# A change to a kernel

A Trainium2 kernel in raw Bass for eight cores. Each change is traced through the code before it is run; then its result is given, and at the end why.

## The inputs

From the reference program:

~~~python
kernel_name = 'mk_adj_resnorm_d1_adj_r2_98479e'
_drawn_inputs = setup_inputs
def setup_inputs(seed: int=0):
    np.random.seed(seed)
    _w = jnp.asarray
    def _rec_inputs():
        import jax
        import jax.numpy as jnp
        _gk = jax.random.key(seed)
        x = 7.22e-05 + 1 * jax.random.normal(jax.random.fold_in(_gk, 1), (128, 64, 256), jnp.float32)
        _a = jax.random.bernoulli(jax.random.fold_in(_gk, 2), 0.125, (64, 64))
        adj = _a.astype(jnp.int32)
        return (x, adj)
    x, adj = _rec_inputs()
    def _L0_gnn_setup():
        import jax, jax.numpy as jnp
        import numpy as np
        LEAKY_ALPHA = 0.01
        NEG_INF = -1000000000.0
        LN_EPS = 1e-05
        def _gat_heads(x, adj, W, a):
            O = W.shape[-1]
            Wh = jnp.einsum('bnf,hfo->bhno', x, W)
            f1 = jnp.einsum('bhno,ho->bhn', Wh, a[:, :O])
            f2 = jnp.einsum('bhno,ho->bhn', Wh, a[:, O:])
            e = f1[:, :, :, None] + f2[:, :, None, :]
            e = jnp.where(e > 0, e, LEAKY_ALPHA * e)
            e = jnp.where(adj[None, None] > 0, e, NEG_INF)
            attn = jax.nn.softmax(e, axis=-1)
            return jnp.einsum('bhnm,bhmo->bhno', attn, Wh)
        key = jax.random.key(seed)
        ks = jax.random.split(key, 10)
        B, N, F_in, F_hid, H, F_out, D_ff = (8, 1024, 256, 256, 4, 256, 256)
        s = 0.05
        return {'enc_inputs': jax.random.normal(ks[0], (B, N, F_in), jnp.float32), 'adj': jax.random.randint(ks[1], (N, N), 0, 2, jnp.int32), 'W_heads': jax.random.normal(ks[2], (H, F_in, F_hid), jnp.float32) * s, 'a_heads': jax.random.normal(ks[3], (H, 2 * F_hid), jnp.float32) * s, 'W_out': jax.random.normal(ks[4], (H * F_hid, F_out), jnp.float32) * s, 'a_out': jax.random.normal(ks[5], (2 * F_out,), jnp.float32) * s, 'w1': jax.random.normal(ks[6], (F_out, D_ff), jnp.float32) * s, 'b1': jnp.zeros((D_ff,), jnp.float32), 'w2': jax.random.normal(ks[7], (D_ff, F_out), jnp.float32) * s, 'b2': jnp.zeros((F_out,), jnp.float32), 'ln_gamma': jnp.ones((F_out,), jnp.float32), 'ln_beta': jnp.zeros((F_out,), jnp.float32)}
    _L0_gnn_all = _L0_gnn_setup()
    _L0_gnn_in = {k: v for k, v in _L0_gnn_all.items() if k in ('W_heads', 'a_heads', 'W_out', 'a_out', 'w1', 'b1', 'w2', 'b2', 'ln_gamma', 'ln_beta')}
    del _L0_gnn_all
    return {'x': x, 'adj': adj, 'L0_gnn_W_heads': _L0_gnn_in['W_heads'], 'L0_gnn_a_heads': _L0_gnn_in['a_heads'], 'L0_gnn_W_out': _L0_gnn_in['W_out'], 'L0_gnn_a_out': _L0_gnn_in['a_out'], 'L0_gnn_w1': _L0_gnn_in['w1'], 'L0_gnn_b1': _L0_gnn_in['b1'], 'L0_gnn_w2': _L0_gnn_in['w2'], 'L0_gnn_b2': _L0_gnn_in['b2'], 'L0_gnn_ln_gamma': _L0_gnn_in['ln_gamma'], 'L0_gnn_ln_beta': _L0_gnn_in['ln_beta']}
def setup_inputs(seed=0):
    import zlib
    import numpy as np
    out = dict(_drawn_inputs(seed))
    spreads = {'L0_gnn_b1': (0.0, 0.1),
     'L0_gnn_b2': (0.0, 0.1),
     'L0_gnn_ln_gamma': (1.0, 0.2),
     'L0_gnn_ln_beta': (0.0, 0.1)}
    factors = {}
    for name, (base, spread) in spreads.items():
        noise = np.random.default_rng([zlib.crc32(name.encode()), seed]).standard_normal(out[name].shape)
        drawn = base * np.exp(spread * noise) if base else spread * noise
        out[name] = jnp.asarray(drawn.astype(out[name].dtype))
    for name, factor in factors.items():
        out[name] = (out[name] * factor).astype(out[name].dtype)
    return out
~~~

## The kernel

This version passes the check below. Parts that the changes do not touch are left out, as marked.

~~~python
from contextlib import ExitStack
import concourse.bass as bass
from concourse import mybir
F32 = mybir.dt.float32
F32R = mybir.dt.float32r
BF16 = mybir.dt.bfloat16
ALU = mybir.AluOpType
ACT = mybir.ActivationFunctionType
X = mybir.AxisListType.X
CORES = 8
P = 128
T = 2
# ... lines 13 to 15 left out
S_STEPS, N_STEPS = 3, 2
UNITS = ((0, 1), (1, 1), (2, 2), (4, 2), (6, 2))
UNIT_BANKS = (6, 4, 5, 6, 6)
POOL_SPREADS, POOL_SHIFTS = (3, 4), (3,)
# ... lines 20 to 27 stand in the diff
    OT = O // P
    KT = HD * OT
    TILES = B * N // P
    ROWS = T * P
    J = T * HD
    WC = O + 2
    assert 2 * N == P and FT == OT == 2 and HD == 4 and TILES == CHUNKS * T and G == T * P // N
    with ExitStack() as ctx:
        def sb(name, shape, dt=F32):
            return ctx.enter_context(nc.sbuf_tensor(name, [P] + shape, dt))[:]
        def sem(name):
# ... lines 39 to 50 stand in the diff
        Wo_hi, Wo_lo = sb("Wo_hi", [KT, WC], F32R), sb("Wo_lo", [KT, WC], F32R)
        w12_sb = sb("w12_sb", [2, OT, O])
        w1_sb, w2_sb = w12_sb[:, 0], w12_sb[:, 1]
        score_w = sb("score_w", [FT, HD * 2])
        place_x = sb("place_x", [B, F])
        x_sb = place_x
        o_full = place_x.rearrange("p b f -> p (b f)")[:, 0:TILES * O].rearrange("p (t o) -> p t o", o=O)
        o_b2 = place_x.rearrange("p b f -> p (b f)")[:, TILES * O:].rearrange("p (t o) -> p t o", o=O)
        place_xT = sb("place_xT", [CHUNKS, FT, ROWS])
# ... lines 60 to 68 stand in the diff
        Wo_raw, wh_all = place_Wo[:, 0:KT * O].rearrange("p (k o) -> p k o", o=O), place_Wo.rearrange("p (t w) -> p t w", w=WC)
        xr = sb("xr", [TILES, O])
        x_hi, x_lo = sb("x_hi", [2, G, F], F32R), sb("x_lo", [2, G, F], F32R)
        f12 = sb("f12", [TILES, HD, 2])
# ... lines 73 to 80 left out
        att2, att2T = sb("att2", [TILES, P]), sb("att2T", [TILES, P])
        spare = sb("spare", [1])
        st1, mv1, ve1, rs1 = sb("st1", [TILES, 6]), sb("mv1", [TILES, 2]), sb("ve1", [TILES]), sb("rs1", [TILES])
        st2, mv2, ve2, rs2 = sb("st2", [TILES, 6]), sb("mv2", [TILES, 2]), sb("ve2", [TILES]), sb("rs2", [TILES])
# ... lines 85 to 98 stand in the diff
        f_done, f_out, s_done, sm1, exp1 = (sem(n) for n in ("f_done", "f_out", "s_done", "sm1", "exp1"))
        diag_ready, shifted = ([sem(n + "_v"), sem(n + "_p")] for n in ("diag_ready", "shifted"))
        scaled = sem("scaled")
        pt_done, pt_hi, pt_lo = sem("pt_done"), sem("pt_hi"), sem("pt_lo")
        y_done, y_hi_s, y_lo_s = sem("y_done"), sem("y_hi_s"), sem("y_lo_s")
        h_done, h_exp, h_min, h_elu, h_hi_s, h_lo_s = (sem(n) for n in ("h_done", "h_exp", "h_min", "h_elu", "h_hi_s", "h_lo_s"))
        w_done, w_out = [sem(f"w_done{t}") for t in range(T)], [sem(f"w_out{t}") for t in range(T)]
        diag2_ready, s2_done, exp2, z2_ready, pt2_done, pt2_out = (sem(n) for n in ("diag2_ready", "s2_done", "exp2", "z2_ready", "pt2_done", "pt2_out"))
        sm2, ln1, ln2 = ([sem(f"{n}_{j}") for j in range(len(RUNS))] for n in ("sm2", "ln1", "ln2"))
        o_done, o_exp, o_min, o_elu, ob_done, ot_done, ot_out = (sem(n) for n in ("o_done", "o_exp", "o_min", "o_elu", "ob_done", "ot_done", "ot_out"))
        h1_done, h1_relu, ff_done, xb_done, y_ready, stored = (sem(n) for n in ("h1_done", "h1_relu", "ff_done", "xb_done", "y_ready", "stored"))
        inv1_done, inv2_done, nm1 = (sem(n) for n in ("inv1_done", "inv2_done", "nm1"))
# ... lines 111 to 141 left out
        def y_psum(t):
            return ps[:, 2 * t:2 * t + 2].rearrange("p f (h n) -> p (f h) n", n=P)
        block = ctx.enter_context(nc.Block())
        @block.sync
# ... lines 146 to 174 stand in the diff
                sp.wait_ge(y_ready, j + 1)
                sp.dma_start(out[:, run_tiles(j)], xr[:, run_tiles(j)]).then_inc(stored, 16)
            sp.wait_ge(stored, 16 * len(RUNS))
        @block.gpsimd
        def _(pool):
# ... lines 180 to 184 left out
            def w_low(h):
                pool.wait_ge(wsplit_hi, h + 1)
                g_.tensor_sub(W_lo[:, h], W_raw[:, h], W_hi[:, h].bitcast(F32)).then_inc(wsplit_lo, 1)
            def wo_low(i):
                pool.wait_ge(wosplit_hi, i + 1)
                k = slice(i * OT, (i + 1) * OT)
                g_.tensor_sub(Wo_lo[:, k, 0:O], Wo_raw[:, k], Wo_hi[:, k, 0:O].bitcast(F32)).then_inc(wosplit_lo, 1)
# ... lines 192 to 195 left out
            def x_low(c):
                pool.wait_ge(xsplit_hi, split_count(c))
                if c >= 2:
                    pool.wait_ge(y_done, FT * T * (c - 1))
                g_.tensor_sub(x_lo[:, c % 2], x_sb[:, c * G:(c + 1) * G], x_hi[:, c % 2].bitcast(F32)).then_inc(xsplit_lo, 1)
            def spread_late_f2(u):
                pool.wait_ge(f_out, min(UNITS[u][0] // T + 1, len(TERM_COPIES)))
                pool.wait_ge(s_done, u - 1)
                g_.tensor_mul(*spread_operands(u)).then_inc(diag_ready[1], 1)
# ... lines 205 to 208 left out
            def h_low(c, h):
                pool.wait_ge(h_hi_s, HD * c + h + 1)
                if c:
                    for t in range(T):
                        pool.wait_ge(w_done[t], c)
                g_.tensor_sub(h_lo[:, h], h_full[:, h], h_hi[:, h].bitcast(F32)).then_inc(h_lo_s, 1)
            def add_b2(j):
# ... lines 216 to 219 left out
                pool.wait_ge(xsplit_lo, split_count(CHUNKS // 2 + (r.stop - 1) * O // (G * F)))
                g_.tensor_add(o_b2[:, r], o_full[:, r], b2_sb.unsqueeze(1).broadcast_to([P, RUNS[j][1], O])).then_inc(ob_done, 1)
            def add_beta():
                pool.wait_ge(s_xr, 16)
                g_.tensor_add(xr, xr, beta_sb.unsqueeze(1).broadcast_to([P, TILES, O])).then_inc(xb_done, 1)
            def inverse_1(j):
                pool.wait_ge(ln1[j], 4)
                r = run_tiles(j)
                g_.tensor_tensor(rs1[:, r], ve1[:, r], half[:, r], ALU.pow).then_inc(inv1_done, 1)
            def inverse_2(j):
                pool.wait_ge(ln2[j], 3)
                r = run_tiles(j)
                g_.tensor_tensor(rs2[:, r], ve2[:, r], half[:, r], ALU.pow).then_inc(inv2_done, 1)
            w_low(0)
            w_low(1)
# ... lines 235 to 269 stand in the diff
            add_b2(2)
# ... lines 271 to 278 stand in the diff
            inverse_2(3)
            inverse_2(4)
        @block.scalar
        def _(act):
# ... lines 283 to 285 left out
            def w_high(h):
                act.wait_ge(s_w[h], 16)
                copy(W_hi[:, h], W_raw[:, h]).then_inc(wsplit_hi, 1)
            def wo_high(i):
                if i == 0:
                    act.wait_ge(s_wo, 16)
# ... lines 292 to 298 stand in the diff
                b = slice(2 * t, 2 * t + 2)
                copy(x_hi[:, 0, b], x_sb[:, b]).then_inc(xsplit_hi, 1)
            def x_high(c):
                act.wait_ge(s_x[c], 16)
                if c >= 2:
                    act.wait_ge(y_done, FT * T * (c - 1))
                copy(x_hi[:, c % 2], x_sb[:, c * G:(c + 1) * G]).then_inc(xsplit_hi, 1)
            def exp_1(u):
                act.wait_ge(*count_of(u, POOL_SHIFTS, shifted))
                e = heads_of(e1_all, u)
                s_.activation(e, e, ACT.Exp).then_inc(exp1, 1)
            def pt_high(u):
# ... lines 311 to 324 left out
            def h_exps(c, h):
                act.wait_ge(h_done, HD * c + h + 1)
                if c:
                    act.wait_ge(h_lo_s, HD * (c - 1) + h + 1)
                s_.activation(h_full[:, h], ps[:, h], ACT.Exp).then_inc(h_exp, 1)
            def h_ramp(c, h):
                act.wait_ge(h_exp, HD * c + h + 1)
                s_.activation(h_full[:, h], h_full[:, h], ACT.Relu, bias=ones[:, 0:1], scale=-1.0).then_inc(h_min, 1)
            def h_high(c, h):
                act.wait_ge(h_elu, HD * c + h + 1)
                if c:
                    for t in range(T):
                        act.wait_ge(w_done[t], c)
                copy(h_hi[:, h], h_full[:, h]).then_inc(h_hi_s, 1)
            def w_copy(c, t):
                act.wait_ge(w_done[t], c + 1)
                if c == 0:
                    act.wait_ge(wosplit_lo, HD)
                copy(wh_all[:, c * T + t], ps[:, 4 + t, 0:WC]).then_inc(w_out[t], 1)
            def exp_2(j):
# ... lines 345 to 351 left out
            def pt2_copy(j):
                act.wait_ge(pt2_done, j + 1)
                copy(att2T[:, run_tiles(j)].rearrange("p t n -> p (t n)"), ps[:, RUN_BANKS[j], 0:RUNS[j][1] * P]).then_inc(pt2_out, 1)
            def o_exps(j):
# ... lines 356 to 361 left out
            def ot_copy(j):
                act.wait_ge(ot_done, j + 1)
                copy(oT[:, run_tiles(j)].rearrange("p t i n -> p (t i n)"), ps[:, RUN_BANKS[j], 0:RUNS[j][1] * O]).then_inc(ot_out, 1)
            def relu(j):
                act.wait_ge(h1_done, j + 1)
                n = RUNS[j][1] * P
                for ft in range(FT):
# ... lines 369 to 488 stand in the diff
        @block.vector
        def _(dve):
            v_ = nc.vector
            def setup():
                v_.memset(block_ones, 0.0).then_inc(s_const_v, 1)
# ... lines 494 to 496 left out
                v_.memset(block_ones[0:N, 0:N], 1.0)
                v_.memset(block_ones[N:P, N:P], 1.0).then_inc(s_const_v, 1)
                dve.wait_ge(s_const, 2)
                v_.tensor_copy(ident_b, ident)
# ... lines 501 to 507 stand in the diff
            def score_weights_v(h):
                dve.wait_ge(s_w[h], 16)
                dve.wait_ge(arow_done, h + 1)
                if h:
                    dve.wait_ge(scorew_out, h)
                for ft in range(FT):
                    for w in range(2):
                        last = v_.tensor_tensor_reduce(out=diag[:, ft, w * O:(w + 1) * O], in0=W_raw[:, h, ft], in1=ps[:, h, w * O:(w + 1) * O],
# ... lines 516 to 525 stand in the diff
                              Wo_hi[:, :, O:WC].bitcast(F32)).then_inc(wocols_lo, 1)
            def f_copy(part):
                c, k = TERM_COPIES[part]
                dve.wait_ge(f_done, c + k)
                v_.tensor_copy(f12[:, c * T:(c + k) * T].rearrange("p t h w -> p (t h w)"),
                               ps[:, TERM_BANKS[c], TERM_COLS[c]:TERM_COLS[c] + k * T * HD * 2]).then_inc(f_out, 1)
            def spread_f2(u):
                dve.wait_ge(f_out, min(UNITS[u][0] // T + 1, len(TERM_COPIES)))
                if u >= 2:
                    dve.wait_ge(s_done, u - 1)
                v_.tensor_mul(*spread_operands(u)).then_inc(diag_ready[0], 1)
            def scores_1(u):
                k, e = UNITS[u][1] * HD, heads_of(e1_all, u)
                psum = ps[:, UNIT_BANKS[u], 0:k * N].rearrange("p (j m) -> p j m", m=N)
                dve.wait_ge(s_done, u + 1)
                v_.tensor_add(e, psum, f_of(u, 0).unsqueeze(2).broadcast_to([P, k, N])).then_inc(sm1, 1)
            def shift_1(u):
# ... lines 543 to 550 left out
            def softmax_1(u):
# ... lines 552 to 558 left out
            def pt_low(u):
                for odd in range(2):
                    dve.wait_ge(pt_hi, 2 * u + odd + 1)
                    v_.tensor_sub(att_part(u, 1, odd), att_psum(u, odd), att_part(u, 0, odd).bitcast(F32)).then_inc(pt_lo, 1)
# ... lines 563 to 569 left out
            def h_finish(c, h):
                dve.wait_ge(h_min, HD * c + h + 1)
                v_.scalar_tensor_tensor(h_full[:, h], h_full[:, h], -1.0, ps[:, h], ALU.mult, ALU.max).then_inc(h_elu, 1)
# ... lines 573 to 594 left out
            def o_finish(j):
# ... lines 596 to 599 left out
                for i, t in enumerate(range(r.start, r.stop)):
                    last = v_.scalar_tensor_tensor(o_full[:, t], ps[:, RUN_BANKS[j], i * O:(i + 1) * O], rz2[:, t:t + 1], o_full[:, t],
# ... lines 602 to 630 left out
            def gamma_1(j):
                r = run_tiles(j)
                dve.wait_ge(ln1[j], 4)
                for t in range(r.start, r.stop):
                    last = v_.scalar_tensor_tensor(z_all[:, t], ffn_sum(j)(t), mv1[:, t, 0:1], gamma_sb, ALU.subtract, ALU.mult)
                last.then_inc(ln1[j], 1)
            def residual_1(j):
# ... lines 638 to 641 left out
                for t in range(r.start, r.stop):
                    last = v_.scalar_tensor_tensor(xr[:, t], z_all[:, t], rs1[:, t:t + 1], xr[:, t], ALU.mult, ALU.add)
                last.then_inc(ln1[j], 1)
            def stats_2(j):
                dve.wait_ge(ln1[j], 6)
                statistics(j, ln2[j], 0, lambda t: xr[:, t], st2, mv2, ve2)
            def norm_2(j):
                r = run_tiles(j)
                dve.wait_ge(inv2_done, j + 1)
                for t in range(r.start, r.stop):
                    last = v_.tensor_scalar(xr[:, t], xr[:, t], mv2[:, t, 0:1], rs2[:, t:t + 1], ALU.subtract, ALU.mult)
                last.then_inc(y_ready, 1)
            setup()
# ... lines 655 to 753 stand in the diff
            gamma_1(4)
# ... lines 755 to 760 stand in the diff
        def _(pe):
            mm = nc.tensor.matmul
            def three(place, pairs, first=True, last=True):
                n = len(pairs)
                for i, ((a_hi, a_lo), (b_hi, b_lo)) in enumerate(pairs):
                    mm(place, a_hi, b_hi, start=first and i == 0, stop=False)
                    mm(place, a_hi, b_lo, start=False, stop=False)
                    ins = mm(place, a_lo, b_hi, start=False, stop=last and i == n - 1)
                return ins
# ... lines 770 to 791 stand in the diff
                    for ft in range(FT):
# ... lines 793 to 806 stand in the diff
                    pe.wait_ge(s_const_v, 3)
                    pe.wait_ge(s_mask, 1)
                if unit_before(u) is not None:
                    pe.wait_ge(pt_lo, 2 * (unit_before(u) + 1))
# ... lines 811 to 813 left out
                mm(place, block_ones, diag[:, u % 2, 0:place.shape[1]], start=False, stop=True).then_inc(s_done, 1)
            def att_transpose(u):
                pe.wait_ge(scaled, u + 1)
                att = heads_of(e1_all, u).rearrange("p (k h) m -> p k (h m)", h=2)
                for k in range(att.shape[1]):
                    ins = nc.tensor.transpose(ps[:, UNIT_BANKS[u], k * P:(k + 1) * P], att[:, k], ident)
                ins.then_inc(pt_done, 1)
            def attend(c, t, ft):
# ... lines 822 to 825 left out
                for b in range(2):
                    n = slice(b * N, (b + 1) * N)
                    place = ps[:, 2 * t + ft].rearrange("p (h n) -> p h n", n=P)[:, :, n]
                    for i, xs in enumerate((x_hi, x_lo)):
                        ins = mm(place, xs[:, c % 2, 2 * t + b, ft * P:(ft + 1) * P], att1T[:, (c * T + t) % (2 * T), :, n], start=i == 0, stop=i == 1)
                ins.then_inc(y_done, 1)
            def head(c, h):
# ... lines 833 to 836 left out
                for ot in range(OT):
                    o = slice(ot * P, (ot + 1) * P)
                    ins = three(ps[:, h, ot * ROWS:(ot + 1) * ROWS],
# ... lines 840 to 869 left out
            def att2_transpose(j):
                r = run_tiles(j)
                pe.wait_ge(exp2, j + 1)
                for i, t in enumerate(range(r.start, r.stop)):
                    ins = nc.tensor.transpose(ps[:, RUN_BANKS[j], i * P:(i + 1) * P], att2[:, t], ident)
                ins.then_inc(pt2_done, 1)
            def attend_2(j):
                r = run_tiles(j)
                pe.wait_ge(pt2_out, j + 1)
                for i, t in enumerate(range(r.start, r.stop)):
                    ins = mm(ps[:, RUN_BANKS[j], i * O:(i + 1) * O], att2T[:, t], wh_all[:, t, 0:O], start=True, stop=True)
                ins.then_inc(o_done, 1)
            def out_transpose(j):
                r = run_tiles(j)
                pe.wait_ge(o_elu, j + 1)
                for i, t in enumerate(range(r.start, r.stop)):
                    for ot in range(OT):
                        k = i * O + ot * P
                        ins = nc.tensor.transpose(ps[:, RUN_BANKS[j], k:k + P], o_full[:, t, ot * P:(ot + 1) * P], ident)
                ins.then_inc(ot_done, 1)
            def ffn_in(j):
# ... lines 891 to 894 left out
                for ft in range(FT):
                    for ot in range(OT):
                        ins = mm(ps[:, RUN_BANKS[j], ft * n:(ft + 1) * n], w1_sb[:, ot, ft * P:(ft + 1) * P], oT[:, r, ot],
                                 start=ot == 0, stop=ot == OT - 1)
                ins.then_inc(h1_done, 1)
            def ffn_add(j):
                pe.wait_ge(ob_done, j + 1)
                pe.wait_ge(h1_relu, j + 1)
                mm(ps[:, RUN_BANKS[j], 0:O], ident, o_b2[:, RUNS[j][0]], start=True, stop=False)
            def ffn_out(j):
                r = run_tiles(j)
                pe.wait_ge(h1_relu, j + 1)
                for i, t in enumerate(range(r.start, r.stop)):
                    for ft in range(FT):
# ... lines 909 to 1029 stand in the diff
def kernel(**inputs):
    import numpy as _np
    import concourse.bacc as _bacc
    from concourse import mybir as _mybir
    from concourse.bass_utils import run_bass_kernel_spmd as _run
    def laid(a):
        return _np.ascontiguousarray(a)
    g = {k.replace("L0_gnn_", ""): _np.asarray(a) for k, a in inputs.items()}
    x, W, W_out = g["x"], g["W_heads"], g["W_out"]
    B, N, F = x.shape
    share = B // CORES
    tiles = share * N // P
# ... lines 1042 to 1059 stand in the diff
    for c in range(CORES):
        own = x[c * share:(c + 1) * share]
        rows = own.reshape(tiles, P, F)
        per_core.append(dict(
            in_x_nodes=laid(_np.concatenate([own.reshape(tiles // T, -1, N, F).transpose(0, 2, 1, 3)] * 2, axis=1)),
            in_x_cols=laid(rows.reshape(tiles // T, T * P, FT, P).transpose(0, 3, 2, 1)),
# ... lines 1066 to 1072 stand in the diff
        args.append(nc.dram_tensor("in_" + name, a.shape, _mybir.dt.from_np(a.dtype), kind="ExternalInput").ap())
    args.append(nc.dram_tensor("out_0", (P, tiles, F), _mybir.dt.float32, kind="ExternalOutput").ap())
    build(nc, *args)
    results = _run(nc, per_core, core_ids=list(range(CORES))).results
    return _np.concatenate([results[c]["out_0"].transpose(1, 0, 2).reshape(share, N, F) for c in range(CORES)], axis=0)
~~~

## The check

Each version is built for the chip and then run in the instruction-level simulator with its race detector on. The run must end, and the outputs must be finite and agree with the reference within bounds. A version can fail by a data race, a semaphore race, a deadlock, NaN or inf, wrong values, a read of memory that it has not written, or a refusal by the build. The simulator fills memory that was never written with NaN and refuses most reads of bytes that still belong to an earlier tile.

## Change 1, to the kernel above

~~~diff
--- before.py
+++ after.py
@@ -20,8 +20,7 @@
 RUNS = ((0, 2), (2, 2), (4, 2), (6, 1), (7, 1))
 RUN_BANKS = (7, 7, 6, 0, 7)
 SUM_ON_PE = (False, False, False, True, True)
-VH = 2
-def build(nc, x_nodes, x_cols, x_rows, adj2, W, W_t, W_out, W_out_t, w12, small, a_row, rows3, out):
+def build(nc, x_nodes, x_cols, x_rows, table, W, W_out, W_out_t, w12, a_row, rows3, out):
     CHUNKS, N2, G, F = x_nodes.shape
     HD, _, FT, O = W.shape
     N, B = N2 // 2, CHUNKS * G
@@ -39,12 +38,12 @@
             return ctx.enter_context(nc.semaphore(name))
         ident, ident_b, ident64 = sb("ident", [P]), sb("ident_b", [P], BF16), sb("ident64", [N])
         block_ones, ones = sb("block_ones", [P]), sb("ones", [1])
-        adj_sb, mask64, mask_b = sb("adj_sb", [N], mybir.dt.int32), sb("mask64", [N]), sb("mask_b", [J, N], BF16)
-        small_sb = sb("small_sb", [HD * OT * 2 + OT * 2 + FT])
-        a_sb = small_sb[:, 0:HD * OT * 2].rearrange("p (h i w) -> p h i w", h=HD, i=OT)
-        ao_sb = small_sb[:, HD * OT * 2:HD * OT * 2 + OT * 2].rearrange("p (i w) -> p i w", i=OT)
-        b1_sb = small_sb[:, HD * OT * 2 + OT * 2:]
-        a_row_sb = sb("a_row_sb", [VH, 2, O])[0:1]
+        mask64, mask_b = sb("mask64", [N]), sb("mask_b", [J, N], BF16)
+        table_sb = sb("table_sb", [N + OT * 2 + FT], mybir.dt.int32)
+        adj_sb, small_sb = table_sb[:, 0:N], table_sb[:, N:].bitcast(F32)
+        ao_sb = small_sb[:, 0:OT * 2].rearrange("p (i w) -> p i w", i=OT)
+        b1_sb = small_sb[:, OT * 2:]
+        a_row_sb = sb("a_row_sb", [HD, 2, O])[0:1]
         rows3_sb = sb("rows3_sb", [3, O])
         b2_sb, gamma_sb, beta_sb = rows3_sb[:, 0], rows3_sb[:, 1], rows3_sb[:, 2]
         W_hi, W_lo = sb("W_hi", [HD, FT, O], F32R), sb("W_lo", [HD, FT, O], F32R)
@@ -60,9 +59,7 @@
         xT, oT = place_xT, place_xT.rearrange("p c f r -> p (c f r)").rearrange("p (t i n) -> p t i n", i=OT, n=P)
         place_W = sb("place_W", [HD, FT, O])
         W_raw, h1 = place_W, place_W.rearrange("p h f o -> p (h f o)").rearrange("p (t i n) -> p t i n", i=FT, n=P)
-        place_Wt = sb("place_Wt", [TILES * HD * N])
-        Wt_sb = place_Wt[:, 0:(HD - VH) * OT * F].rearrange("p (h i f) -> p h i f", i=OT, f=F)
-        e1_all = place_Wt.rearrange("p (j m) -> p j m", m=N)
+        e1_all = sb("e1_all", [TILES * HD, N])
         place_Wot = sb("place_Wot", [OT, KT * P])
         Wot_sb, z_all = place_Wot, place_Wot.rearrange("p i k -> p (i k)").rearrange("p (t o) -> p t o", o=O)
         place_Wo = sb("place_Wo", [KT * WC])
@@ -85,14 +82,13 @@
         half = sb("half", [TILES])
         ps = ctx.enter_context(nc.psum_tensor("ps", [P, 8, 512], F32))[:]
         BOOT, WO_COLS = 7, 64
-        TERM_BANKS, TERM_COLS, TERM_COPIES = (7, 5, 7, 7), (0, 0, 128, 144), ((0, 1), (1, 1), (2, 2))
-        s_small, s_arow, s_adj, s_rows3, s_wot, s_wo, s_w12, s_xr = (sem("load_" + n) for n in ("small", "a_row", "adj", "rows3", "wot", "wo", "w12", "xr"))
-        s_wt = [sem(f"load_wt{i}") for i in range(HD - VH)]
+        TERM_BANKS, TERM_COLS, TERM_COPIES = (7, 5, 6, 6), (0, 0, 0, 16), ((0, 1), (1, 1), (2, 2))
+        s_table, s_arow, s_rows3, s_wot, s_wo, s_w12, s_xr = (sem("load_" + n) for n in ("table", "a_row", "rows3", "wot", "wo", "w12", "xr"))
         s_w = [sem(f"load_w{i}") for i in range(HD)]
         s_xt = [sem(f"load_xt{c}") for c in range(CHUNKS)]
         s_x = [sem(f"load_x{c}") for c in range(CHUNKS)]
         s_const, s_const_v, s_mask = sem("const"), sem("const_v"), sem("mask")
-        arow_done, scorew_done, scorew_out = sem("arow_done"), sem("scorew_done"), sem("scorew_out")
+        arow_done, scorew_out = sem("arow_done"), sem("scorew_out")
         wocols_done, wocols_hi, wocols_lo = sem("wocols_done"), sem("wocols_hi"), sem("wocols_lo")
         wsplit_hi, wsplit_lo, wosplit_hi, wosplit_lo = sem("wsplit_hi"), sem("wsplit_lo"), sem("wosplit_hi"), sem("wosplit_lo")
         xsplit_hi, xsplit_lo = sem("xsplit_hi"), sem("xsplit_lo")
@@ -146,29 +142,25 @@
         def _(sp):
             def load_w(h):
                 sp.dma_start(W_raw[:, h], W[h]).then_inc(s_w[h], 16)
-            def load_wt(h):
-                sp.dma_start(Wt_sb[:, h], W_t[h]).then_inc(s_wt[h], 16)
             def load_xt(c):
                 sp.dma_start(xT[:, c], x_cols[c]).then_inc(s_xt[c], 16)
             def load_x(c):
                 sp.dma_start(x_sb[:, c * G:(c + 1) * G], x_nodes[c]).then_inc(s_x[c], 16)
             load_w(0)
-            load_wt(0)
             load_w(1)
-            load_wt(1)
             load_xt(0)
+            load_x(0)
             load_xt(1)
+            load_w(2)
+            load_w(3)
             sp.dma_start(Wot_sb, W_out_t).then_inc(s_wot, 16)
-            load_x(0)
+            sp.dma_start(Wo_raw, W_out).then_inc(s_wo, 16)
+            load_x(1)
+            load_xt(2)
             load_xt(3)
-            load_w(2)
-            load_xt(2)
-            load_x(1)
-            load_w(3)
-            sp.dma_start(Wo_raw, W_out).then_inc(s_wo, 16)
             load_x(2)
+            sp.dma_start(w12_sb, w12).then_inc(s_w12, 16)
             sp.dma_start(rows3_sb, rows3).then_inc(s_rows3, 16)
-            sp.dma_start(w12_sb, w12).then_inc(s_w12, 16)
             load_x(3)
             sp.dma_start(xr, x_rows).then_inc(s_xr, 16)
             for j in range(len(RUNS)):
@@ -235,35 +227,35 @@
             x_low_first(0)
             x_low_first(1)
             w_low(2)
+            w_low(3)
+            x_low(1)
             spread_late_f2(3)
-            x_low(1)
-            w_low(3)
+            spread_late_f2(4)
+            wo_low(0)
+            wo_low(1)
+            wo_low(2)
+            wo_low(3)
             h_low(0, 0)
-            wo_low(0)
+            h_low(0, 1)
             less_max(3)
-            wo_low(1)
-            h_low(0, 1)
-            wo_low(2)
             h_low(0, 2)
-            wo_low(3)
             h_low(0, 3)
-            spread_late_f2(4)
+            add_beta()
             x_low(2)
+            x_low(3)
             h_low(1, 0)
             h_low(1, 1)
             h_low(1, 2)
             h_low(1, 3)
-            x_low(3)
-            add_beta()
             add_b2(0)
             h_low(2, 0)
             h_low(2, 1)
             h_low(2, 2)
+            h_low(2, 3)
             inverse_1(0)
-            h_low(2, 3)
+            inverse_2(0)
             add_b2(1)
             h_low(3, 0)
-            inverse_2(0)
             h_low(3, 1)
             h_low(3, 2)
             h_low(3, 3)
@@ -271,8 +263,8 @@
             inverse_1(1)
             inverse_2(1)
             add_b2(3)
+            inverse_1(2)
             add_b2(4)
-            inverse_1(2)
             inverse_2(2)
             inverse_1(3)
             inverse_1(4)
@@ -292,7 +284,7 @@
                 k = slice(i * OT, (i + 1) * OT)
                 copy(Wo_hi[:, k, 0:O], Wo_raw[:, k]).then_inc(wosplit_hi, 1)
             def wo_columns_high():
-                act.wait_ge(wocols_done, 1)
+                act.wait_ge(wocols_done, KT)
                 copy(Wo_hi[:, :, O:WC], ps[:, BOOT, WO_COLS:WO_COLS + KT * 2].rearrange("p (k w) -> p k w", w=2)).then_inc(wocols_hi, 1)
             def x_high_first(t):
                 act.wait_ge(s_x[0], 16)
@@ -369,120 +361,119 @@
                     last = s_.activation(h1[:, run_tiles(j), ft], ps[:, RUN_BANKS[j], ft * n:(ft + 1) * n], ACT.Relu, bias=b1_sb[:, ft:ft + 1])
                 last.then_inc(h1_relu, 1)
             act.dma_start(a_row_sb, a_row).then_inc(s_arow, 16)
-            act.dma_start(adj_sb, adj2).then_inc(s_adj, 16)
-            act.dma_start(small_sb, small).then_inc(s_small, 16)
+            act.dma_start(table_sb, table).then_inc(s_table, 16)
             w_high(0)
             w_high(1)
+            x_high_first(0)
+            x_high_first(1)
             exp_1(0)
             exp_1(1)
-            x_high_first(0)
-            x_high_first(1)
-            wo_columns_high()
+            w_high(2)
             pt_high(0)
+            w_high(3)
             pt_high(1)
-            w_high(2)
             first_y_high(0, 0)
             first_y_high(0, 1)
             first_y_high(1, 0)
             first_y_high(1, 1)
+            wo_columns_high()
+            exp_1(2)
+            wo_high(0)
+            wo_high(1)
             x_high(1)
+            wo_high(2)
+            wo_high(3)
             h_exps(0, 0)
             h_ramp(0, 0)
-            exp_1(2)
-            w_high(3)
             h_exps(0, 1)
+            h_ramp(0, 1)
             h_high(0, 0)
-            h_ramp(0, 1)
+            pt_high(2)
+            h_high(0, 1)
             h_exps(0, 2)
-            wo_high(0)
-            wo_high(1)
+            h_exps(0, 3)
             h_ramp(0, 2)
-            h_high(0, 1)
-            pt_high(2)
-            h_exps(0, 3)
             h_ramp(0, 3)
+            h_high(0, 2)
             exp_1(3)
-            wo_high(2)
-            wo_high(3)
-            h_high(0, 2)
+            h_high(0, 3)
             y_high(1, 0)
             y_high(1, 1)
-            h_high(0, 3)
+            x_high(2)
+            x_high(3)
+            w_copy(0, 0)
+            w_copy(0, 1)
             pt_high(3)
-            x_high(2)
             h_exps(1, 0)
             h_ramp(1, 0)
             h_exps(1, 1)
-            w_copy(0, 1)
             h_ramp(1, 1)
-            w_copy(0, 0)
+            exp_2(0)
             h_high(1, 0)
+            h_exps(1, 2)
             h_high(1, 1)
-            x_high(3)
-            h_exps(1, 2)
             h_ramp(1, 2)
-            exp_2(0)
+            pt2_copy(0)
             h_exps(1, 3)
             h_ramp(1, 3)
+            h_high(1, 2)
             exp_1(4)
-            h_high(1, 2)
-            pt2_copy(0)
             h_high(1, 3)
             y_high(2, 0)
             y_high(2, 1)
             o_exps(0)
+            w_copy(1, 1)
+            pt_high(4)
+            w_copy(1, 0)
             h_exps(2, 0)
-            w_copy(1, 0)
+            h_ramp(2, 0)
             ot_copy(0)
-            pt_high(4)
-            h_ramp(2, 0)
             h_exps(2, 1)
-            w_copy(1, 1)
             h_ramp(2, 1)
+            h_exps(2, 2)
+            h_ramp(2, 2)
+            relu(0)
             h_high(2, 0)
-            h_exps(2, 2)
-            relu(0)
-            h_high(2, 1)
-            h_ramp(2, 2)
             h_exps(2, 3)
             h_ramp(2, 3)
+            h_high(2, 1)
             h_high(2, 2)
             h_high(2, 3)
             y_high(3, 0)
             y_high(3, 1)
             exp_2(1)
+            w_copy(2, 1)
             pt2_copy(1)
             w_copy(2, 0)
-            w_copy(2, 1)
+            o_exps(1)
             h_exps(3, 0)
             h_ramp(3, 0)
-            o_exps(1)
+            h_exps(3, 1)
+            ot_copy(1)
+            h_high(3, 0)
             exp_2(2)
-            h_exps(3, 1)
+            h_exps(3, 2)
             h_ramp(3, 1)
-            h_high(3, 0)
-            h_exps(3, 2)
-            ot_copy(1)
+            pt2_copy(2)
             h_ramp(3, 2)
             h_high(3, 1)
-            pt2_copy(2)
             h_exps(3, 3)
             h_high(3, 2)
+            h_ramp(3, 3)
             relu(1)
-            h_ramp(3, 3)
             o_exps(2)
             h_high(3, 3)
             w_copy(3, 0)
+            ot_copy(2)
             w_copy(3, 1)
-            ot_copy(2)
             exp_2(3)
-            exp_2(4)
             pt2_copy(3)
-            pt2_copy(4)
             relu(2)
             o_exps(3)
+            exp_2(4)
+            pt2_copy(4)
+            ot_copy(3)
             o_exps(4)
-            ot_copy(3)
             relu(3)
             ot_copy(4)
             relu(4)
@@ -501,7 +492,7 @@
                 v_.tensor_add(ident64, ident[:, 0:N], ident[:, N:P]).then_inc(s_const_v, 1)
                 v_.memset(att2, 0.0)
             def mask():
-                dve.wait_ge(s_adj, 16)
+                dve.wait_ge(s_table, 16)
                 v_.tensor_scalar(mask64, adj_sb, 0.0, BIG, ALU.is_gt, ALU.mult).then_inc(s_const_v, 1)
                 dve.wait_ge(s_const_v, 4)
                 v_.tensor_scalar(mask_b, mask64.unsqueeze(1).broadcast_to([P, J, N]), -BIG, None, ALU.add).then_inc(s_mask, 1)
@@ -516,10 +507,6 @@
                                                        scale=1.0, scalar=0.0, op0=ALU.mult, op1=ALU.add,
                                                        accum_out=score_w[:, ft, h * 2 + w:h * 2 + w + 1])
                 last.then_inc(scorew_out, 1)
-            def score_w_copy():
-                dve.wait_ge(scorew_done, 1)
-                n = (HD - VH) * 2
-                v_.tensor_copy(score_w[:, :, VH * 2:], ps[:, BOOT, 0:FT * n].rearrange("p (f k) -> p f k", k=n)).then_inc(scorew_out, 1)
             def wo_columns_low():
                 dve.wait_ge(wocols_hi, 1)
                 v_.tensor_sub(Wo_lo[:, :, O:WC], ps[:, BOOT, WO_COLS:WO_COLS + KT * 2].rearrange("p (k w) -> p k w", w=2),
@@ -655,99 +642,99 @@
             mask()
             score_weights_v(0)
             score_weights_v(1)
-            score_w_copy()
+            score_weights_v(2)
+            score_weights_v(3)
             f_copy(0)
             spread_f2(0)
-            f_copy(1)
             spread_f2(1)
-            spread_f2(2)
             scores_1(0)
             shift_1(0)
             scores_1(1)
             shift_1(1)
             softmax_1(0)
             softmax_1(1)
-            wo_columns_low()
             pt_low(0)
+            f_copy(1)
             pt_low(1)
-            scores_1(2)
+            spread_f2(2)
             first_y_low(0, 0)
             first_y_low(0, 1)
             first_y_low(1, 0)
             first_y_low(1, 1)
+            scores_1(2)
+            shift_1(2)
+            wo_columns_low()
+            softmax_1(2)
             f_copy(2)
-            shift_1(2)
+            scores_1(3)
             h_finish(0, 0)
-            scores_1(3)
-            softmax_1(2)
+            shift_1(3)
             h_finish(0, 1)
-            shift_1(3)
+            pt_low(2)
             h_finish(0, 2)
-            pt_low(2)
             h_finish(0, 3)
             softmax_1(3)
             y_low(1, 0)
             y_low(1, 1)
+            spread_g2(0)
             pt_low(3)
+            scores_2(0)
             h_finish(1, 0)
-            spread_g2(0)
             h_finish(1, 1)
-            scores_2(0)
+            sums_2(0)
             scores_1(4)
+            h_finish(1, 2)
             shift_1(4)
-            h_finish(1, 2)
             h_finish(1, 3)
             softmax_1(4)
             y_low(2, 0)
-            sums_2(0)
             y_low(2, 1)
             o_finish(0)
+            pt_low(4)
+            spread_g2(1)
             h_finish(2, 0)
-            spread_g2(1)
-            pt_low(4)
             h_finish(2, 1)
             h_finish(2, 2)
+            h_finish(2, 3)
             add_out(0)
-            h_finish(2, 3)
             stats_1(0)
+            scores_2(1)
             gamma_1(0)
-            scores_2(1)
             y_low(3, 0)
+            residual_1(0)
             y_low(3, 1)
             sums_2(1)
-            residual_1(0)
             spread_g2(2)
+            stats_2(0)
+            o_finish(1)
+            norm_2(0)
+            h_finish(3, 0)
             scores_2(2)
-            o_finish(1)
-            h_finish(3, 0)
             sums_2(2)
             h_finish(3, 1)
-            stats_2(0)
             h_finish(3, 2)
             h_finish(3, 3)
             o_finish(2)
             add_out(1)
             stats_1(1)
+            spread_g2(3)
             gamma_1(1)
-            norm_2(0)
-            spread_g2(3)
             residual_1(1)
+            scores_2(3)
             spread_g2(4)
-            scores_2(3)
-            scores_2(4)
             stats_2(1)
             sums_2(3)
-            sums_2(4)
+            scores_2(4)
             norm_2(1)
             o_finish(3)
-            o_finish(4)
+            sums_2(4)
             add_out(2)
             stats_1(2)
+            o_finish(4)
             gamma_1(2)
             residual_1(2)
             stats_2(2)
             stats_1(3)
-            norm_2(2)
             gamma_1(3)
             stats_1(4)
             residual_1(3)
@@ -755,6 +742,7 @@
             stats_2(3)
             residual_1(4)
             stats_2(4)
+            norm_2(2)
             norm_2(3)
             norm_2(4)
         @block.tensor
@@ -770,22 +758,13 @@
             def a_spread():
                 pe.wait_ge(s_const_v, 2)
                 pe.wait_ge(s_arow, 16)
-                for h in range(VH):
+                for h in range(HD):
                     mm(ps[:, h], block_ones[0:1, 0:1].broadcast_to([1, P]), a_row_sb[:, h].rearrange("p w o -> p (w o)"), start=True, stop=True).then_inc(arow_done, 1)
-            def score_weights():
-                pe.wait_ge(s_small, 16)
-                for h in range(HD - VH):
-                    pe.wait_ge(s_wt[h], 16)
-                    for ft in range(FT):
-                        k = (ft * (HD - VH) + h) * 2
-                        for ot in range(OT):
-                            ins = mm(ps[:, BOOT, k:k + 2], Wt_sb[:, h, ot, ft * P:(ft + 1) * P], a_sb[:, VH + h, ot], start=ot == 0, stop=ot == OT - 1)
-                ins.then_inc(scorew_done, 1)
             def score_terms(c):
                 if c == 0:
-                    pe.wait_ge(scorew_out, VH + 1)
+                    pe.wait_ge(scorew_out, HD)
                 if c == 2:
-                    pe.wait_ge(wocols_lo, 1)
+                    pe.wait_ge(pt_lo, 2)
                 pe.wait_ge(s_xt[c], 16)
                 for t in range(T):
                     k = TERM_COLS[c] + t * HD * 2
@@ -793,14 +772,14 @@
                         ins = mm(ps[:, TERM_BANKS[c], k:k + HD * 2], xT[:, c, ft, t * P:(t + 1) * P], score_w[:, ft],
                                  start=ft == 0, stop=ft == FT - 1)
                 ins.then_inc(f_done, 1)
-            def wo_columns():
-                pe.wait_ge(s_wot, 16)
-                pe.wait_ge(s_small, 16)
-                pe.wait_ge(f_out, 1)
-                for k in range(KT):
-                    for ot in range(OT):
-                        ins = mm(ps[:, BOOT, WO_COLS + 2 * k:WO_COLS + 2 * k + 2], Wot_sb[:, ot, k * P:(k + 1) * P], ao_sb[:, ot],
-                                 start=ot == 0, stop=ot == OT - 1)
+            def wo_column(k):
+                if k == 0:
+                    pe.wait_ge(s_wot, 16)
+                    pe.wait_ge(s_table, 16)
+                    pe.wait_ge(f_out, 1)
+                for ot in range(OT):
+                    ins = mm(ps[:, BOOT, WO_COLS + 2 * k:WO_COLS + 2 * k + 2], Wot_sb[:, ot, k * P:(k + 1) * P], ao_sb[:, ot],
+                             start=ot == 0, stop=ot == OT - 1)
                 ins.then_inc(wocols_done, 1)
             def score_spread(u):
                 if u == 0:
@@ -909,121 +888,164 @@
                         ins = mm(ps[:, RUN_BANKS[j], i * O:(i + 1) * O], h1[:, t, ft], w2_sb[:, ft], start=ft == 0 and not SUM_ON_PE[j],
                                  stop=ft == FT - 1)
                 ins.then_inc(ff_done, 1)
+            def warm_early(n):
+                for i in range(n):
+                    mm(ps[:, 5, 0:P], block_ones, block_ones, start=True, stop=True)
+            def warm_scores(n):
+                pe.wait_ge(scorew_out, HD)
+                for i in range(n):
+                    mm(ps[:, 3, 0:P], block_ones, block_ones, start=True, stop=True)
+            def warm_y(n):
+                pe.wait_ge(pt_lo, 4)
+                for i in range(n):
+                    mm(ps[:, 4, 0:P], block_ones, block_ones, start=True, stop=True)
             def keep_warm(n):
                 for i in range(n):
                     mm(ps[:, 3, 0:P], block_ones, block_ones, start=True, stop=True)
             a_spread()
-            score_weights()
+            warm_early(1)
+            warm_early(1)
+            warm_early(1)
+            warm_early(1)
+            warm_early(1)
+            warm_early(1)
             score_terms(0)
-            score_terms(1)
+            warm_scores(1)
+            warm_scores(1)
+            warm_scores(1)
+            warm_scores(1)
+            warm_scores(1)
+            warm_scores(1)
+            warm_scores(1)
+            warm_scores(1)
+            warm_scores(1)
+            warm_scores(1)
+            warm_scores(1)
+            warm_scores(1)
+            warm_scores(1)
+            warm_scores(1)
             score_spread(0)
             score_spread(1)
-            score_spread(2)
-            wo_columns()
+            score_terms(1)
             att_transpose(0)
             att_transpose(1)
             attend(0, 0, 0)
             attend(0, 0, 1)
             attend(0, 1, 0)
             attend(0, 1, 1)
+            warm_y(1)
+            warm_y(1)
+            warm_y(1)
+            warm_y(1)
+            warm_y(1)
+            warm_y(1)
+            score_spread(2)
+            wo_column(0)
+            wo_column(1)
+            wo_column(2)
+            wo_column(3)
+            wo_column(4)
+            wo_column(5)
+            wo_column(6)
+            wo_column(7)
+            head(0, 0)
+            head(0, 1)
             score_terms(2)
             score_terms(3)
-            head(0, 0)
-            head(0, 1)
-            score_spread(3)
             head(0, 2)
             head(0, 3)
+            score_spread(3)
             att_transpose(2)
             project(0, 0, 0)
+            project(0, 1, 0)
+            project(0, 0, 1)
+            project(0, 1, 1)
             attend(1, 0, 0)
-            project(0, 1, 0)
             attend(1, 0, 1)
             attend(1, 1, 0)
             attend(1, 1, 1)
-            project(0, 1, 1)
-            project(0, 0, 1)
+            project(0, 1, 2)
+            project(0, 0, 2)
+            project(0, 1, 3)
+            project(0, 0, 3)
             att_transpose(3)
-            project(0, 0, 2)
-            project(0, 1, 2)
             head(1, 0)
             head(1, 1)
-            project(0, 1, 3)
-            project(0, 0, 3)
-            head(1, 2)
             score_spread_2(0)
             score_spread(4)
+            head(1, 2)
+            att2_transpose(0)
+            attend(2, 0, 0)
+            attend(2, 0, 1)
             head(1, 3)
-            attend(2, 0, 0)
+            attend_2(0)
             project(1, 1, 0)
-            attend(2, 0, 1)
             project(1, 0, 0)
-            att2_transpose(0)
-            project(1, 1, 1)
             project(1, 0, 1)
-            attend_2(0)
             attend(2, 1, 0)
             attend(2, 1, 1)
-            project(1, 0, 2)
+            project(1, 1, 1)
             project(1, 1, 2)
             project(1, 1, 3)
+            att_transpose(4)
+            project(1, 0, 2)
             project(1, 0, 3)
-            att_transpose(4)
             head(2, 0)
             out_transpose(0)
             head(2, 1)
             head(2, 2)
             ffn_in(0)
+            attend(3, 0, 0)
             head(2, 3)
             ffn_out(0)
-            attend(3, 0, 0)
             project(2, 0, 0)
-            project(2, 0, 1)
+            project(2, 1, 0)
             score_spread_2(1)
             attend(3, 0, 1)
             attend(3, 1, 0)
             attend(3, 1, 1)
-            project(2, 1, 0)
+            project(2, 0, 1)
             project(2, 1, 1)
             project(2, 1, 2)
+            project(2, 1, 3)
+            att2_transpose(1)
             project(2, 0, 2)
-            att2_transpose(1)
             project(2, 0, 3)
-            project(2, 1, 3)
+            attend_2(1)
             head(3, 0)
-            attend_2(1)
+            head(3, 1)
             score_spread_2(2)
-            head(3, 1)
+            out_transpose(1)
             head(3, 2)
-            out_transpose(1)
+            head(3, 3)
             att2_transpose(2)
-            head(3, 3)
+            project(3, 0, 0)
+            project(3, 1, 0)
             ffn_in(1)
             attend_2(2)
-            project(3, 1, 0)
-            project(3, 0, 0)
+            project(3, 0, 1)
             ffn_out(1)
-            project(3, 0, 1)
             project(3, 0, 2)
             project(3, 0, 3)
+            out_transpose(2)
             project(3, 1, 1)
             project(3, 1, 2)
+            score_spread_2(3)
             project(3, 1, 3)
-            out_transpose(2)
-            score_spread_2(3)
-            keep_warm(1)
-            score_spread_2(4)
             ffn_in(2)
             att2_transpose(3)
-            att2_transpose(4)
+            score_spread_2(4)
             attend_2(3)
-            attend_2(4)
             ffn_out(2)
             out_transpose(3)
+            att2_transpose(4)
+            keep_warm(1)
+            attend_2(4)
+            ffn_in(3)
+            keep_warm(2)
             out_transpose(4)
-            keep_warm(2)
-            ffn_in(3)
+            ffn_add(3)
             ffn_in(4)
-            ffn_add(3)
             ffn_out(3)
             ffn_add(4)
             ffn_out(4)
@@ -1042,18 +1064,14 @@
     HD, _, O = W.shape
     FT, OT = F // P, O // P
     D = g["w1"].shape[1]
-    small = _np.concatenate([g["a_heads"].reshape(HD, 2, OT, P).transpose(3, 0, 2, 1).reshape(P, -1),
-                             g["a_out"].reshape(2, OT, P).transpose(2, 1, 0).reshape(P, -1),
-                             g["b1"].reshape(-1, P).T], axis=1)
+    small = laid(_np.concatenate([g["a_out"].reshape(2, OT, P).transpose(2, 1, 0).reshape(P, -1), g["b1"].reshape(-1, P).T], axis=1))
     shared = {
-        "in_adj": laid(_np.concatenate([g["adj"]] * 2, axis=0)),
+        "in_table": laid(_np.concatenate([_np.concatenate([g["adj"]] * 2, axis=0).astype(_np.int32), small.view(_np.int32)], axis=1)),
         "in_W": laid(W.reshape(HD, FT, P, O).transpose(0, 2, 1, 3)),
-        "in_W_t": laid(W[2:].reshape(HD - 2, F, OT, P).transpose(0, 3, 2, 1)),
-        "in_a_row": laid(g["a_heads"][:2].reshape(1, 2, 2, O)),
+        "in_a_row": laid(g["a_heads"].reshape(1, HD, 2, O)),
         "in_W_out": laid(W_out.reshape(-1, P, O).transpose(1, 0, 2)),
         "in_W_out_t": laid(W_out.T.reshape(OT, P, -1).transpose(1, 0, 2)),
         "in_w12": laid(_np.stack([g["w1"].reshape(OT, P, D), g["w2"].reshape(-1, P, O)]).transpose(2, 0, 1, 3)),
-        "in_small": laid(small),
         "in_rows3": laid(_np.broadcast_to(_np.stack([g["b2"], g["ln_gamma"], g["ln_beta"]])[None], (P, 3, O))),
     }
     per_core = []
@@ -1066,7 +1084,7 @@
             in_x_rows=laid(rows.transpose(1, 0, 2)),
             **shared))
     nc = _bacc.Bacc("TRN2", target_bir_lowering=False, num_devices=CORES)
-    order = ["x_nodes", "x_cols", "x_rows", "adj", "W", "W_t", "W_out", "W_out_t", "w12", "small", "a_row", "rows3"]
+    order = ["x_nodes", "x_cols", "x_rows", "table", "W", "W_out", "W_out_t", "w12", "a_row", "rows3"]
     args = []
     for name in order:
         a = per_core[0]["in_" + name]
~~~

### Trace

1. The diff, in order.
- Constants, signature, tiles: `VH`, `W_t`, `small`, `adj2` go; `table_sb` holds the adjacency and the small tables; `a_row_sb` grows from `[2, 2, O]` to `[HD, 2, O]`; `e1_all` gets its own tile.
- PSUM: `TERM_BANKS` becomes (7, 5, 6, 6) with columns 0, 0, 0, 16. Semaphores: `s_table` replaces two, `scorew_done` goes.
- SP: the load order changes. Pool: `w_low(3)`, `spread_late_f2(4)`, `x_low(3)`, `add_beta` and `inverse_2(0)` move.
- ACT: `wo_columns_high` waits for `KT`; the list is reordered.
- DVE: `mask` waits on `s_table`; `score_w_copy` goes; four `score_weights_v`; the list is reordered.
- PE: `a_spread` covers four heads, `score_weights` goes, `score_terms` waits change, `wo_column(k)` is per k, warm matmuls go to banks 5, 3 and 4, and the list is reordered.
- Host: `in_table`, full `in_a_row`.

2. Table. The host joins 64 int32 adjacency columns with `small.view(int32)`: a_out gives OT*2 = 4 and b1 gives 2, so 70, equal to `N + OT * 2 + FT`. `ao_sb` is columns 0:4 of the bitcast part and `b1_sb` 4:6, matching the concatenation. Both halves are 4 bytes wide, so the bitcast keeps alignment. `mask` waits `s_table` 16, and `wo_column(0)` does too. `relu` reads `b1_sb` on ACT with no printed wait on the table, but ACT passes `wait_ge(wocols_done, KT)` earlier and PE waited for the load before those increments. Ordered.

3. Space. `a_row_sb` rises from 4096 to 8192 bytes a partition; the other sizes stay or shrink. `e1_all` is 32 * 64 * 4 = 8192, as `place_Wt` was. Some tiles are left out, so no total can be formed.

4. Score weights. `a_spread` writes banks 0 to 3, 512 columns each, one full bank, one increment per head. `score_weights_v(h)` waits `arow_done` h+1 and `scorew_out` h, so scratch `diag` is reused in order. `scorew_out` ends at 4; `score_terms(0)` waits for `HD` = 4. All eight `score_w` columns are then written on DVE. The count closes.

5. Warm matmuls. `warm_early` writes bank 5 after `a_spread` waited `s_const_v` 2, so `block_ones` is whole; bank 5 has no reader yet. `warm_scores` writes bank 3: could `score_weights_v(3)` still be reading it? It waits `scorew_out` 4. `warm_y` writes bank 4, where unit 1's transpose lay; `wait_ge(pt_lo, 4)` covers both DVE subtractions, which themselves waited for ACT's `pt_hi`. `keep_warm` at the tail touches bank 3 after `project(3, t, 3)`, which needs the last head's values.

6. Term banks. c=1 goes to bank 5, read by `f_copy(1)`. `spread_f2(2)` waits `f_out` min(2//2+1, 3) = 2, and unit 2's spread depends on that diagonal. c=2 and c=3 go to bank 6, columns 0:16 and 16:32, after `pt_lo` 2, which is unit 0's end. `f_copy(2)` waits `f_done` 4 and reads 32 columns. `spread_late_f2(3)` waits `f_out` 3 before unit 3 overwrites bank 6. `spread_late_f2(4)` waits `s_done` 3, the end of unit 2, the prior user of diag slot 0.

7. The removed `wait_ge(wocols_lo, 1)`. Does anything still place `wo_columns_low` before PE's projections and bank 7's reuse? DVE issues `wo_columns_low` before `f_copy(2)` and `h_finish(0, 0)`. PE's third unit depends on `diag_ready[1]`, Pool's multiply after `f_out` 3. The DVE is in-order, so the path stands. ACT's read precedes through `wocols_hi`.

8. `wo_column`: eight increments against `KT` = 8; bank 7 columns 64:80, after `f_out` 1 freed it. The old single increment and its count 1 both went.

9. Early deadlock trace. PE: spreads 0 and 1, terms 1, transposes, attends, `warm_y`, spread 2, `wo_column` 0 to 7, head(0,0), head(0,1), terms 2 and 3. DVE reaches `spread_f2(2)` after `pt_low(1)`, then `first_y_low`, then `scores_1(2)`. ACT passes `first_y_high`, `wo_columns_high`, `exp_1(2)`. Pool's `x_low(1)` needs ACT's `x_high(1)`, which comes after `exp_1(2)` and two `wo_high`; none needs Pool's later entries. `less_max(3)` follows `h_low(0, 1)`, needing `h_high(0, 1)`, which precedes `exp_1(3)`. No cycle.

10. Middle trip. `attend(2, 0, 0)` and `attend(2, 0, 1)` now stand before `head(1, 3)`, and `attend(3, 0, 0)` before `head(2, 3)`. They write banks 0 and 1, so the needed reads are `h_finish(1, 0)` and `(1, 1)`, and for c=3 `h_finish(2, 0)`. A wait on that bank's own head is met; a wait for all four heads of the previous chunk would block. The deciding lines of `attend` are left out.

11. `project(0, 1, 0)` in bank 5 now precedes `attend(1, 0, 0)`, while `att_transpose(2)` left unit 2 in bank 5 for `pt_high(2)` and `pt_low(2)`. It needs `pt_lo` 6. `project`'s waits are left out; nothing printed shows them missing.

12. `scores_2(1)` now precedes `gamma_1(0)`. Run 1 uses bank 7 after run 0, whose last PSUM reader should be `add_out(0)`, issued before it. `score_spread_2`'s exact wait is left out.

13. Pool's `inverse_2(0)` directly after `inverse_1(0)` needs `stats_2(0)`. Before it DVE does `y_low(3, 1)`, `sums_2(1)` and `spread_g2(2)`, needing chunk 2's projections and thus `h_low(2, 3)`, already issued on Pool. `norm_2(2)` moves later, but stays between `norm_2(1)` and `norm_2(3)`, so `y_ready` still counts runs in order.

14. Tail. Pool's `inverse_1(2)` before `add_b2(4)` needs `stats_1(2)`, which stands before `o_finish(4)` on DVE. ACT: `relu(2)`, `o_exps(3)`, `exp_2(4)`; PE has `ffn_in(2)` and `attend_2(3)` ahead of their users. `score_spread_2(3)` in bank 0 comes after `project(3, 1, 2)`, past head 0's last read. `x_low(3)` waits `y_done` 8, four attends each for chunks 0 and 1, issued before.

15. Per-tile projection order stays h = 0 to 3 for each t in every chunk, so accumulation begins and ends properly in banks 4 and 5.

16. Weighing. No printed line gives a certain fault. Among the open places are the earlier attends (a hang, if their wait were coarse) and `project(0, 1, 0)` in bank 5 (a race, if unguarded). The riskiest new accesses with printed guards are the warm matmuls, closed by `scorew_out` 4 and `pt_lo` 4, and the bank 6 terms, closed by `pt_lo` 2 and `f_out` 3. The forecast is a pass.

Verdict before the run: it passes the check (chance of passing: 73 in 100).

### Result

The version passed the check.

## Why change 1 passed

A near version failed with a data race:

~~~text
PsumBankConflict: PSUM bank conflict (core 0): PE WRITE(ps) and the earlier DVE READ(ps) both use PSUM bank 7, partitions 0-31, and nothing orders them: the earlier instruction is DVE instruction #74 and engine PE is only synchronized with DVE instructions through #69.
Prior Instruction I-632 : DVE TensorTensor wait:S[wocols_hi]>=1 out=[dt.float32r@Wo_lo_set+256:[[2064, 128], [258, 8], [1, 2]]] in=[dt.float32@ps_set+3648:[[4096, 128], [1, 16]], dt.float32@Wo_hi_set+256:[[2064, 128], [258, 8], [1, 2]]] op=AluOpType.subtract  update:S[wocols_lo]++1
[cut]
~~~

From that version to this one (the hunks that bear on the fault; 3 others are left out):

~~~diff
--- before.py
+++ after.py
@@ -83,5 +83,5 @@
         ps = ctx.enter_context(nc.psum_tensor("ps", [P, 8, 512], F32))[:]
         BOOT, WO_COLS = 7, 64
-        TERM_BANKS, TERM_COLS, TERM_COPIES = (7, 5, 7, 7), (0, 0, 128, 144), ((0, 1), (1, 1), (2, 2))
+        TERM_BANKS, TERM_COLS, TERM_COPIES = (7, 5, 6, 6), (0, 0, 0, 16), ((0, 1), (1, 1), (2, 2))
         s_table, s_arow, s_rows3, s_wot, s_wo, s_w12, s_xr = (sem("load_" + n) for n in ("table", "a_row", "rows3", "wot", "wo", "w12", "xr"))
         s_w = [sem(f"load_w{i}") for i in range(HD)]
@@ -764,4 +764,6 @@
                 if c == 0:
                     pe.wait_ge(scorew_out, HD)
+                if c == 2:
+                    pe.wait_ge(pt_lo, 2)
                 pe.wait_ge(s_xt[c], 16)
                 for t in range(T):
~~~

The easiest place to break was the removed `pe.wait_ge(wocols_lo, 1)` in `score_terms`. In the kernel before the change it kept PE's chunk 2 terms, in bank 7, behind `wo_columns_low`, DVE's read of bank 7 columns 64:80.

The near version lacked that wait and still had `TERM_BANKS` (7, 5, 7, 7). Its message names that read: I-632 waits `wocols_hi`, updates `wocols_lo`, and reads `ps_set+3648`, which is 7 * 512 + 64. PE knew DVE only through #69 and the read is #74. The PE write is cut off, but the repair shown takes only the terms of chunks 2 and 3 out of bank 7, so it points to `score_terms`, whose first such call is `score_terms(2)`. Disjoint columns do not help, since the Trainium skill on PSUM says two engines on one bank and quadrant collide whatever the address.

This version passes because `TERM_BANKS` is (7, 5, 6, 6). Bank 6 last held unit 0, whose final DVE read raises `pt_lo` to 2. The new `pe.wait_ge(pt_lo, 2)` covers it, and on PE's queue `warm_y`'s `pt_lo` 4 comes earlier still. `f_copy(2)` raises `f_out` to 3, and Pool's `spread_late_f2(3)` waits for that before building unit 3's diagonal. `wo_columns_low` stands before `f_copy(2)` on DVE, so the same chain shields bank 7's later reuse.

The trace in hindsight. The forecast was right. Step 6 decided it, placing the chunk 2 and 3 terms in bank 6 behind `pt_lo` 2, and step 7 followed the removed `wocols_lo` wait to bank 7's reuse. Neither says that the terms' move out of bank 7 is what made the removal safe.

Step 7 has one false phrase: "PE's third unit depends on `diag_ready[1]`". `POOL_SPREADS` is (3, 4), so this is unit 3, the fourth in `UNITS`; the third, unit 2, is spread on DVE.

Steps 10, 11 and 12 rested on left-out waits in `attend`, `project` and `score_spread_2`. The simulator pass settles those doubts for the checker: no hang and no race in bank 5 or 7. The chip was not run.

To carry over. When a wait that kept a PE write off a bank is removed, recount which bank each later PE write uses and find the wait that covers the last DVE or ACT read of that whole bank, not just of its columns.
